# A change to a kernel

A Trainium2 kernel in raw Bass. Each change is traced through the code before it is run; then its result is given, and at the end why.

## The inputs

From the reference program:

~~~python
kernel_name = 'mk_cond_resid_d4_seqx_r8_958dd9'
~~~

The reference program's inputs, by name, type and shape:

~~~text
x: float32 [128, 32, 256]
itok_B_1_198: int32 [128]
itok_Bx257_0_4111: int32 [128, 257]
itok_B_37_3939: int32 [128]
itok_B_0_6: int32 [128]
itok_B_0_7: int32 [128]
fside_8xS_0: float32 [8, 32]
L0_cond_weights: float32 [200, 32, 32]
L1_cond_Wq: float32 [256, 256]
L1_cond_Wk: float32 [128, 256]
L1_cond_Wv: float32 [128, 256]
L1_cond_Wo: float32 [256, 256]
L1_cond_q_norm_scale: float32 [32]
L1_cond_k_norm_scale: float32 [32]
L1_cond_k_blocks: float32 [4112, 4, 16, 32]
L1_cond_v_blocks: float32 [4112, 4, 16, 32]
L2_cond_W: float32 [256, 256]
L2_cond_A: float32 [8, 16, 256]
L2_cond_Bm: float32 [8, 256, 16]
L2_cond_scalings: float32 [8]
L3_cond_weights: float32 [8, 32, 32]
~~~

## The kernel

This version passes the check below. Parts that the changes do not touch are left out, as marked.

~~~python
import numpy as np
import concourse.bass as bass
from concourse import mybir
from contextlib import ExitStack
F32 = mybir.dt.float32
I32 = mybir.dt.int32
ALU = mybir.AluOpType
ACT = mybir.ActivationFunctionType
AX = mybir.AxisListType
P = 128
B, T, D = 128, 32, 256
ROWS = B * T
BPT = P // T
TILES = ROWS // P
G, GSZ, HD = 4, 2, 32
# ... lines 16 to 18 left out
BLK = 16
# ... lines 20 to 27 left out
WS = 3
NW = B * WS
RS = 11
RSP = 12
KEYS = RS * BLK
KC = KEYS // 2
PH = 4
# ... lines 35 to 40 left out
RANK = 16
NAD = P // RANK
# ... lines 43 to 56 left out
def build(nc, a):
    ctx = ExitStack()
    with ctx:
        def sb(name, shape, dt=F32):
            return ctx.enter_context(nc.sbuf_tensor(name, shape, dt))
        def sem(name):
            return ctx.enter_context(nc.semaphore(name))
# ... lines 64 to 73 left out
        writer_keys = dram("writer_keys", [NW])
        block_rows = dram("block_rows", [NW * BLK, 2 * KV])
        block_rows_by_b = block_rows.rearrange("(b j o) e -> j b (o e)", j=WS, o=BLK)
        x1_T = dram("x1_T", [2, P, ROWS])
        q_T = dram("q_T", [GSZ, P, ROWS])
        merged_k = dram("merged_k", [NW, ROW_B])
        merged_v = dram("merged_v", [NW, ROW_B])
        merged_v_by_head = merged_v.rearrange("n (g e) -> (n g) e", g=G)
        k_slots = dram("k_slots", [2, B * RSP], I32)
        v_slots = dram("v_slots", [2, B * G * RSP], I32)
        ident = sb("ident", [P, P])
        wqkv = sb("wqkv", [P, 2, 512])
        woT = sb("woT", [P, GSZ, D])
# ... lines 87 to 89 left out
        head_scale = sb("head_scale", [P, G])
# ... lines 91 to 103 left out
        slot_idx = sb("slot_idx", [P, PH, 2 * 3 + 2 * RSP], I32)
        slot_now = sb("slot_now", [P, 2 * 3 + 2 * RSP], I32)
# ... lines 106 to 108 left out
        w_idx = sb("w_idx", [P, WS], I32)
        idx_cols = sb("idx_cols", [P, 4], I32)
        arena = sb("arena", [P, 25600])
        rows_all = arena[:, 0:12288].rearrange("p (j e) -> p j e", j=WS)
        rows_kv = arena[:, 0:12288].rearrange("p (j o n e) -> p j n o e", j=WS, o=BLK, n=2)
        blk_k = arena[:, 12288:18432].rearrange("p (j e) -> p j e", j=WS)
        blk_v = arena[:, 18432:24576].rearrange("p (j e) -> p j e", j=WS)
        k_raw = arena[:, 0:6144].rearrange("p (u g o d) -> p u g o d", u=3, g=G, o=BLK)
        v_raw = arena[:, 6144:11776]
        kT = arena[:, 11776:17408].rearrange("p (b k) -> p b k", b=PB)
        vK = arena[:, 17408:25600].rearrange("p (c d n) -> p c d n", c=2, d=HD)
        ring = sb("ring", [P, 8032])
        stage = ring[:, 4608:7680]
        wq_n = stage[:, 0:512].rearrange("p (c n) -> p c n", c=2)
        wk_n = stage[:, 512:768]
        wv_n = stage[:, 768:1024]
        wo_n = stage[:, 1024:1536].rearrange("p (c n) -> p c n", c=2)
        w_n = stage[:, 1536:2048].rearrange("p (c n) -> p c n", c=2)
        a_n = stage[:, 2048:2304]
        wo_p = stage[:, 2560:3072].rearrange("p (c h n) -> p c h n", c=2, h=GSZ)
        bm_n = stage[:, 2304:2560].rearrange("p (c n r) -> p c n r", c=2, n=NAD)
        small = sb("small", [P, 3264])
        table = small[:, 0:TP]
        hot_r = small[:, 272:272 + NBLK]
        hot_w = small[:, 544:544 + NBLK]
        iota_row = small[:, 816:816 + NBLK]
        wkey_bc = small[:, 1088:1088 + NW]
        order_bc = small[:, 1472:1472 + NW]
        scrap = small[:, 1856:1856 + NW]
        m_bc = small[:, 2240:2240 + B]
        tmp_bc = small[:, 2368:2368 + B]
        read_blk = small[:, 2496:2496 + RSP]
        read_w = small[:, 2512:2512 + RSP]
        wblk = small[:, 2528:2528 + WS]
        wkey = small[:, 2532:2532 + WS]
        own_w = small[:, 2540:2540 + WS]
        limits = small[:, 2544:2553].rearrange("p (n j) -> p n j", j=WS)
# ... lines 146 to 157 left out
        same_key = small[:, 2880:2880 + NW]
        later_key = small[:, 544:544 + NW]
        table_i = sb("table_i", [P, NBLK], I32)
        kv_bc_i = sb("kv_bc_i", [P, 2, B], I32)
        r_int = sb("r_int", [P, 2 * RSP + 2 * G * RSP], I32)
        n_idx_bc = sb("n_idx_bc", [P, B], I32)
        def cut(at, n):
            return ring[:, at:at + n]
        PAIR = 2 * P
        PAIRS = TILES // 2
        xt = [t.rearrange("p (i d) -> p i d", i=2) for t in (spare[:, 0:512], spare[:, 512:1024], arena[:, 24576:25088], arena[:, 25088:25600])]
        qT_ph = sb("qT_ph", [P, GSZ, PROWS])
# ... lines 170 to 175 left out
        kv_o = [arena[:, 12288 + 512 * s:12800 + 512 * s].rearrange("p (i n) -> p i n", i=2) for s in range(PAIRS)]
        q_o = [cut(5632 + 512 * s, 512).rearrange("p (i n) -> p i n", i=2) for s in range(2)]
        qt = [cut(at, 512).rearrange("p (h r) -> p h r", h=GSZ) for at in (6656, 7168, 1024, 4096)]
# ... lines 179 to 201 left out
        q_bd = [q_area[:, 1024 * s:1024 * s + 1024].rearrange("p (b g n) -> p b g n", b=BPT, g=G) for s in range(2)]
        oT_ph = small[:, 0:GSZ * PROWS].rearrange("p (h r) -> p h r", h=GSZ)
        low = small[:, GSZ * PROWS:GSZ * PROWS + 512]
        bank = [ctx.enter_context(nc.psum_tensor(f"bank{i}", [P, 512], F32)) for i in range(8)]
        names = """weights_in qkv_in const_in table_in kv_in idx_in w0_gath w3_gath w0_eye w3_eye w0_out w3_out w0_in w3_in b3_in
            w0_clear w3_clear row_const tab_const pool_const ident_ready pool_step held wtr_done wtr_moved w_eye dve_pre
            angles_ready act_pre dve_tab keys_out keys_back xt_in0 xt_in1 xt_in2 xt_in3 l0_done x1_ready x1_out0 x1_out1
# ... lines 209 to 215 stand in the diff
            o_moved y_done y_moved lo_done lo_moved x3_done x3_moved l3_done l3_moved out_done0 out_done1""".split()
        S = {n: sem(n) for n in names}
        block = ctx.enter_context(nc.Block())
        def rounds(do, last):
            for r in range(last):
                do(r, r % 4, lambda lo, hi=99: lo <= r < hi)
# ... lines 222 to 228 left out
        wtr = []
        for c in range(2):
            for oc in range(2):
                wtr.append((wq_n[:, oc, c * P:c * P + P],
                            wqkv[:, c, 0:D].rearrange("p (h g d) -> p g h d", h=GSZ, g=G)[:, 2 * oc:2 * oc + 2], True))
            wtr.append((wk_n[:, c * P:c * P + P], wqkv[:, c, D:D + KV], False))
            wtr.append((wv_n[:, c * P:c * P + P], wqkv[:, c, D + KV:D + 2 * KV], False))
        for oc in range(2):
            for h in range(GSZ):
                wtr.append((wo_p[:, oc, h, :],
                            woT[:, h, oc * P:oc * P + P], False))
            for c in range(2):
                wtr.append((w_n[:, oc, c * P:c * P + P], wT[:, c, oc * P:oc * P + P], False))
            wtr.append((a_n[:, oc * P:oc * P + P], aT[:, oc, :], False))
# ... lines 243 to 249 stand in the diff
                             (kv_col[:, 0:1], a["itok_B_37_3939"].rearrange("(b o) -> b o", o=1))):
                sp.dma_start(dst, src).then_inc(S["table_in"], 16)
            lens = a["itok_B_37_3939"].rearrange("(o b) -> o b", o=1)
            sp.dma_start(kv_bc_i[:, 0, :], lens.broadcast_to([P, B])).then_inc(S["kv_in"], 16)
# ... lines 254 to 259 stand in the diff
                        sp.wait_ge(S["l0_done"], r - 3)
                    sp.dma_start(xt[s4], x_rows[PAIR * r:PAIR * r + PAIR, :].rearrange("(i p) d -> p i d", p=P)
                                 ).then_inc(S[f"xt_in{s4}"], 16)
                if on(3, PAIRS + 3):
                    here = r - 3
                    sp.wait_ge(S["x1_ready"], r - 2)
                    sp.dma_start(x1_T.rearrange("c p r -> p c r")[:, :, PAIR * here:PAIR * here + PAIR], x1t[here % 2]
                                 ).then_inc(S[f"x1_out{here % 2}"], 16)
                if r == 3:
                    for dst, src in ((wo_n, a["L1_cond_Wo"].rearrange("(c p) d -> p c d", p=P)),
                                     (w_n, a["L2_cond_W"].rearrange("(c p) d -> p c d", p=P)),
                                     (a_n, a["L2_cond_A"].rearrange("n r d -> (n r) d")),
                                     (bm_n[:, 0], a["L2_cond_Bm"].rearrange("n (c p) r -> c p n r", p=P)[0]),
                                     (bm_n[:, 1], a["L2_cond_Bm"].rearrange("n (c p) r -> c p n r", p=P)[1])):
                        sp.dma_start(dst, src).then_inc(S["weights_in"], 16)
            rounds(a1, PAIRS + 3)
            for s in range(2):
                sp.wait_ge(S[f"x1_out{s}"], 16 * (PAIRS // 2))
            def a2(r, s4, on):
                if on(0, PAIRS):
                    if on(4):
                        sp.wait_ge(S["q_done"], r - 3)
                    elif on(2):
                        sp.wait_ge(S["kv_done"], PAIRS)
                    sp.dma_start(x1q[s4], x1_T.rearrange("c p r -> p c r")[:, :, PAIR * r:PAIR * r + PAIR]
                                 ).then_inc(S[f"x1_in{s4}"], 16)
# ... lines 286 to 297 stand in the diff
                for j in range(BPT):
                    sp.dma_start(w3_bd[T * j:T * j + T, :, T * j:T * j + T],
                                 w3_by_b.rearrange("(i j) (t d) -> j t i d", j=BPT, d=T)[j][:, bass.ds(ph * 8, 8), :]
                                 ).then_inc(S["w3_in"], 16)
            def store(ph, i):
                sp.wait_ge(S["l3_moved"], 8 * ph + i + 1)
                sp.dma_start(out_rows[bass.ds(ph * PROWS + i * P, P), :], o_t[i % 2]).then_inc(S[f"out_done{i % 2}"], 16)
            def load_q(ph, half):
                sp.dma_start(qT_ph[:, :, half * UROWS:(half + 1) * UROWS],
                             q_T.rearrange("h p r -> p h r")[:, :, bass.ds(ph * PROWS + half * UROWS, UROWS)]).then_inc(S[f"q_in{half}"], 16)
            def load_x1(ph, half):
                sp.dma_start(xT_ph[:, :, half * UROWS:(half + 1) * UROWS],
                             x1_T.rearrange("c p r -> p c r")[:, :, bass.ds(ph * PROWS + half * UROWS, UROWS)]
                             ).then_inc(S[f"x1_unit{half}"], 16)
            def phase(ph, later, more):
                if later:
                    sp.wait_ge(S["x3_done"], 8 * ph - 4)
                load_x1(ph, 0)
                if later:
                    for i in range(4, 8):
                        store(ph - 1, i)
                    sp.wait_ge(S["x3_done"], 8 * ph)
                load_x1(ph, 1)
                if later:
                    sp.wait_ge(S["l3_done"], 8 * ph)
                else:
                    sp.wait_ge(S["w3_clear"], 1)
                load_w3(ph)
                if more:
                    sp.wait_ge(S["qbd_ready"], 8 * ph + 4)
# ... lines 328 to 330 left out
                if more:
                    sp.wait_ge(S["qbd_ready"], 8 * ph + 8)
# ... lines 333 to 336 left out
            phases(sp, phase)
            for i in range(4, 8):
                store(PH - 1, i)
            for s in range(2):
                sp.wait_ge(S[f"out_done{s}"], 16 * PH * 4)
        @block.gpsimd
        def _(pool):
# ... lines 344 to 362 left out
            link(g.memset(ident[:, :], 0.0))
            link(g.affine_select(out=ident[:, :], in_=ident[:, :], compare_op=ALU.not_equal, fill=1.0, base=0,
                                 pattern=[[-1, P]], channel_multiplier=1))
            g.engine_nop().then_inc(S["ident_ready"], 1)
            g.iota(order_bc, pattern=[[1, WS], [WS, B]], base=1, channel_multiplier=0,
                   allow_small_or_imprecise_dtypes=True).then_inc(S["row_const"], 1)
            g.iota(own_w, pattern=[[1, WS]], base=1, channel_multiplier=WS,
                   allow_small_or_imprecise_dtypes=True).then_inc(S["row_const"], 1)
# ... lines 371 to 377 stand in the diff
            g.indirect_dma_start(gathered[:, 1, :], None, a["L3_cond_weights"].rearrange("s c d -> s (c d)"),
                                 bass.IndirectOffsetOnAxis(ap=idx_cols[:, 1:2], axis=0),
                                 bounds_check=7, oob_is_err=False).then_inc(S["w3_gath"], 16)
# ... lines 381 to 392 stand in the diff
                g.tensor_tensor(w_n[:, oc, oc * P:oc * P + P], w_n[:, oc, oc * P:oc * P + P], ident[:, :], op=ALU.add
                                ).then_inc(S["w_eye"], 1)
                for h in range(GSZ):
                    g.tensor_copy(wo_p[:, oc, h, :].rearrange("p (g d) -> p g d", g=G),
                                  wo_n[:, oc, :].rearrange("p (g h d) -> p g h d", g=G, h=GSZ)[:, :, h, :]).then_inc(S["w_eye"], 1)
            pool.wait_ge(S["w3_gath"], 32)
            for j in range(BPT):
                m = mask_wide[T * j:T * j + T, :]
                link(g.memset(m, 0.0))
                link(g.affine_select(out=m, in_=m, compare_op=ALU.is_ge, fill=NEG, base=OFFS,
                                     pattern=[[-1, KEYS + OFFS]], channel_multiplier=1))
# ... lines 404 to 410 stand in the diff
                for i in range(2):
                    g.indirect_dma_start(block_rows, bass.IndirectOffsetOnAxis(ap=row_idx[:, 2 * r + i:2 * r + i + 1], axis=0),
                                         kv_o[r][:, i, :], None, bounds_check=NW * BLK - 1, oob_is_err=False
                                         ).then_inc(S["rows_out"], 16)
                if r == 0:
                    link(g.memset(head_scale[:, :], SCALE))
                    link(g.affine_select(out=head_scale[:, :], in_=head_scale[:, :], compare_op=ALU.is_ge, fill=0.0, base=0,
                                         pattern=[[-T, BPT]], channel_multiplier=1))
                    link(g.affine_select(out=head_scale[:, :], in_=head_scale[:, :], compare_op=ALU.is_ge, fill=0.0, base=T - 1,
# ... lines 420 to 428 stand in the diff
                              rows_kv[:, j, 1, :, :].rearrange("p o (g d) -> p g o d", g=G)).then_inc(S["v_spread"], 1)
                pool.wait_ge(S["v_spread"], j + 1)
                pool.dma_start(merged_v.rearrange("(b j) e -> j b e", j=WS)[j], blk_v[:, j, :]).then_inc(S["merged_v_out"], 16)
            pool.wait_ge(S["slots_back"], 64)
            pool.wait_ge(S["k_spread"], WS)
            def gather(n, i):
                done = ("orig_in", "merged_in")[n]
                if i < 3:
                    g.indirect_dma_start(k_raw[:, i].rearrange("p g o d -> p (g o d)"), None, (k_by_block, merged_k)[n],
                                         bass.IndirectOffsetOnAxis(ap=slot_now[:, 3 * n + i:3 * n + i + 1], axis=0),
                                         bounds_check=(CACHE, NW)[n] - 1, oob_is_err=False).then_inc(S[done], 16)
                else:
                    r = i - 3
                    c = 6 + RSP * n + r
                    g.indirect_dma_start(v_raw[:, ROW_G * r:ROW_G * (r + 1)], None, (v_by_head, merged_v_by_head)[n],
                                         bass.IndirectOffsetOnAxis(ap=slot_now[:, c:c + 1], axis=0),
                                         bounds_check=(CACHE, NW)[n] * G - 1, oob_is_err=False).then_inc(S[done], 16)
            NG = 3 + RS
            g.tensor_copy(slot_now[:, :], slot_idx[:, 0, :]).then_inc(S["slots_now"], 1)
# ... lines 448 to 451 left out
            pool.wait_ge(S["merged_k_out"], 16 * WS)
            pool.wait_ge(S["merged_v_out"], 16 * WS)
            for i in range(NG):
                gather(1, i)
            pool.wait_ge(S["qtr_done"], PAIRS)
            def phase(ph, later, more):
                for b in range(PB + 1):
                    if b < PB:
                        if b >= 8:
                            pool.wait_ge(S["shifted_done"], 2 * (ph * PB + b - 7))
                        elif later:
                            pool.wait_ge(S["shifted_done"], 2 * (ph * PB))
                        at = pool.value_load(mask_at[0:1, bass.ds(ph * PB + b, 1)], min_val=0, max_val=OFFS)
                        g.tensor_tensor(masks[b % 8], mask_wide[:, bass.ds(at, KEYS)],
                                        cols[:, 15:16].broadcast_to([P, KEYS]), op=ALU.add).then_inc(S["mask_ready"], 1)
                    if more and b >= 1:
                        if b == 1:
# ... lines 469 to 471 left out
                            g.tensor_copy(slot_now[:, :], slot_idx[:, bass.ds(ph + 1, 1), :].rearrange("p h e -> p (h e)")
# ... lines 473 to 487 left out
        def _(pe):
# ... lines 489 to 491 left out
            for n in range(NQKV):
                if n >= 4:
                    pe.wait_ge(S["wtr_moved"], n - 3)
                nc.tensor.transpose(bank[n % 4][:, 0:P], wtr[n][0], ident[:, :]).then_inc(S["wtr_done"], 1)
            pe.wait_ge(S["wtr_moved"], NQKV)
            pe.wait_ge(S["w0_in"], 16 * 2 * BPT)
            def a1(r, s4, on):
                s = s4 % 2
                if on(0, PAIRS):
                    if on(2):
                        pe.wait_ge(S["x1_ready"], r - 1)
                    pe.wait_ge(S[f"xt_in{s4}"], 16 + 4 * (r - s4))
                    for i in range(2):
                        for c in range(2):
                            last = mm(bank[s][:, c * PAIR + i * P:c * PAIR + i * P + P], xt[s4][:, i, c * P:c * P + P],
                                      w0_bd[r // 8][:, (2 * r + i) % 16, :], start=True, stop=True)
                    last.then_inc(S["l0_done"], 1)
                if on(1, PAIRS + 1):
                    pe.wait_ge(S["x1_ready"], r)
# ... lines 511 to 513 left out
                    for i in range(2):
                        for c in range(2):
                            last = mm(bank[2 + (r - 1) % 4][:, i * 256:i * 256 + 256], x1t[1 - s][:, c, i * P:i * P + P],
                                      wqkv[:, c, D:2 * D], start=c == 0, stop=c == 1)
                    last.then_inc(S["kv_done"], 1)
                if r == 1:
# ... lines 520 to 532 stand in the diff
                    pe.wait_ge(S[f"x1_in{s4}"], 16 + 4 * (r - s4))
                    if on(4):
                        pe.wait_ge(S["dve_q"], 5 * (r - 4) + 2)
                    else:
                        pe.wait_ge(S["dve_a"], 5 * (PAIRS - 4 + r) + 2)
                        pe.wait_ge(S["v_copied"], PAIRS - 3 + r)
                    for i in range(2):
                        for c in range(2):
                            last = mm(bank[2 + s4][:, i * 256:i * 256 + 256], x1q[s4][:, c, i * P:i * P + P],
                                      wqkv[:, c, 0:D], start=c == 0, stop=c == 1)
                    last.then_inc(S["q_done"], 1)
                if on(2, PAIRS + 2):
                    pe.wait_ge(S["q_ready"], r - 1)
                    if on(4):
                        pe.wait_ge(S["qt_ready"], r - 3)
                    elif on(2, 3):
                        pe.wait_ge(S["idx_ready"], BPT)
                    for h in range(GSZ):
                        for i in range(2):
# ... lines 552 to 557 stand in the diff
                r0 = UROWS * half
                what, q = piece
                if what == "y":
                    if q == 0:
# ... lines 562 to 565 left out
                    for h in range(GSZ):
                        last = mm(bank[5 + q][:, :], woT[:, h, q * P:q * P + P], oT_ph[:, h, r0:r0 + UROWS],
                                  start=h == 0, stop=h == GSZ - 1)
                    last.then_inc(S["y_done"], 1)
                elif what == "lo":
                    pe.wait_ge(S["y_moved"], 2 * unit + 2)
                    for c in range(2):
                        last = mm(bank[5][:, :], aT[:, c, :], xT_ph[:, c, r0:r0 + UROWS], start=c == 0, stop=c == 1)
                    last.then_inc(S["lo_done"], 1)
                elif what == "x3":
# ... lines 576 to 579 left out
                    for c in range(2):
                        mm(bank[6][:, 0:D], xT_ph[:, c, rr], wT[:, c, :], start=c == 0, stop=False)
                    mm(bank[6][:, 0:D], low[:, q * P:q * P + P], bT[:, :], start=False, stop=True).then_inc(S["x3_done"], 1)
                else:
                    pe.wait_ge(S["x3_moved"], 4 * unit + q + 1)
                    pe.wait_ge(S["w3_in"], 16 * BPT * turn)
                    if q or not first:
                        pe.wait_ge(S["l3_moved"], 4 * unit + q)
                    mm(bank[7][:, 0:D], w3_bd[:, 4 * half + q, :], x3[q % 2], start=True, stop=True).then_inc(S["l3_done"], 1)
            def transpose_keys(ph, u, later):
# ... lines 590 to 593 left out
                for n in range(4 * u, 4 * u + 4):
                    if n >= 2:
                        pe.wait_ge(S[f"ktr_moved{n % 2}"], 6 * ph + n // 2)
                    for o in range(4):
                        last = nc.tensor.transpose(bank[n % 2][:, o * P:o * P + P], k_perm[u % 2][(n % 4) // 2][:, 4 * (n % 2) + o, :], ident[:, :])
                    last.then_inc(S["ktr_done"], 1)
            def phase(ph, later, more):
# ... lines 601 to 603 left out
                for step in range(STEPS):
                    b = step
                    if b < PB:
                        if b % BPT == 0:
                            pe.wait_ge(S["qbd_ready"], 8 * ph + b // BPT + 1)
                        if b >= 2:
                            pe.wait_ge(S["shifted_done"], 2 * (ph * PB + b - 1))
                        elif later:
# ... lines 612 to 666 left out
        def _(dve):
# ... lines 668 to 693 left out
            v.tensor_scalar(wkey[:, 2:3], wkey[:, 2:3], -1.0, None, ALU.add).then_inc(S["dve_tab"], 1)
# ... lines 695 to 720 left out
            dve.wait_ge(S["keys_back"], 16)
# ... lines 722 to 740 left out
            dve.wait_ge(S["key_step"], 4 * WS + 1)
# ... lines 742 to 764 left out
            def match_step(n):
                link(v.scalar_tensor_tensor(scrap, wkey_bc, read_blk[:, n:n + 1], order_bc, ALU.is_equal, ALU.mult))
# ... lines 767 to 769 left out
            def scale_heads(ps, heads, rs, chain):
                v.tensor_tensor(by_head(nrm, heads), ps,
                                rs.rearrange("p (i h) -> p i h", i=2)[:, :, :, None].broadcast_to([P, 2, heads, HD]),
                                op=ALU.mult).then_inc(S[chain], 1)
            def rotate_heads(heads, table, at, chain):
                v.tensor_tensor(by_head(rot_c, heads), by_head(nrm, heads),
                                table[:, 0, at, :][:, :, None, :].broadcast_to([P, 2, heads, HD]), op=ALU.mult).then_inc(S[chain], 1)
                for half in range(2):
                    o, m = half * 16, 16 - half * 16
                    v.tensor_tensor(by_head(rot_s, heads)[:, :, :, o:o + 16], by_head(nrm, heads)[:, :, :, m:m + 16],
                                    table[:, 1, at, o:o + 16][:, :, None, :].broadcast_to([P, 2, heads, 16]), op=ALU.mult
                                    ).then_inc(S[chain], 1)
            def a1(r, s4, on):
                s = s4 % 2
                if on(1, PAIRS + 1):
                    dve.wait_ge(S["sq_done"], r)
                    v.reduce_sum(ssum[1 - s][:, 0:2 * G], sq[1 - s][:, 0:2 * KV].rearrange("p (h d) -> p h d", d=HD), axis=AX.X
                                 ).then_inc(S["ms_done"], 1)
                if on(2, PAIRS + 2):
# ... lines 789 to 792 left out
                    v.reciprocal(rstd[s][:, 0:2 * G], rtmp[s][:, 0:2 * G]).then_inc(S["dve_a"], 1)
                if r == 2:
                    dve.wait_ge(S["idx_turned"], 1)
                    for j in range(BPT):
                        v.tensor_copy(row_idx[T * j:T * j + T, :], bank[7][0:T, j:B:BPT]).then_inc(S["idx_ready"], 1)
# ... lines 798 to 800 left out
                if on(2, PAIRS + 2):
                    dve.wait_ge(S["dve_a"], base + 1)
                    ps = bank[2 + (s4 - 2) % 4][:, :].rearrange("p (i h d) -> p i h d", i=2, d=HD)
                    scale_heads(ps[:, :, 0:G, :], G, rstd[s][:, 0:2 * G], "dve_a")
                    dve.wait_ge(S["dve_a"], base + 2)
                    rotate_heads(G, tables, slice(2 * r - 4, 2 * r - 2), "dve_a")
                if on(6):
                    match_step(r - 6)
# ... lines 809 to 815 stand in the diff
            link(v.tensor_scalar(idx_cols[:, 3:4], kv_col[:, 1:2], 4, None, ALU.logical_shift_right))
            link(v.tensor_copy(cols[:, 2:3], idx_cols[:, 3:4]))
            link(v.tensor_scalar(adapt[:, :], n_idx_bc[:, :], cols[:, 2:3], cols[:, 0:1], ALU.is_equal, ALU.mult))
            link(v.tensor_scalar(r_hit, read_w, 0.5, None, ALU.is_gt))
# ... lines 820 to 822 left out
            for n, t in enumerate((r_a, r_b)):
                link(v.tensor_copy(r_int[:, RSP * n:RSP * n + RSP].rearrange("p (q u) -> p q u", u=3),
                                   t.rearrange("p (u q) -> p q u", u=3)))
                for g in range(G):
                    link(v.tensor_scalar(r_int[:, 24 + 48 * n + RSP * g:24 + 48 * n + RSP * g + RSP], t, float(G), float(g),
                                         ALU.mult, ALU.add))
            v.engine_nop().then_inc(S["dve_tab"], 1)
            def a2(r, s4, on):
                s = s4 % 2
                if on(1, PAIRS + 1):
                    dve.wait_ge(S["qsq_done"], r)
                    v.reduce_sum(ssum[1 - s][:, 0:2 * H], sq[1 - s].rearrange("p (h d) -> p h d", d=HD), axis=AX.X
                                 ).then_inc(S["qms_done"], 1)
                if on(2, PAIRS + 2):
                    base = 5 * (r - 2)
                    dve.wait_ge(S["qsqrt_done"], r - 1)
                    if on(3):
                        dve.wait_ge(S["q_ready"], r - 2)
                    else:
                        dve.wait_ge(S["rows_ready"], PAIRS)
                    v.reciprocal(rstd[s], rtmp[s]).then_inc(S["dve_q"], 1)
                    dve.wait_ge(S["dve_q"], base + 1)
                    ps = bank[2 + (s4 - 2) % 4][:, :].rearrange("p (i h d) -> p i h d", i=2, d=HD)
                    scale_heads(ps, H, rstd[s], "dve_q")
                    dve.wait_ge(S["dve_q"], base + 2)
                    rotate_heads(H, q_tables, slice(2 * r - 4, 2 * r - 2), "dve_q")
                    dve.wait_ge(S["dve_q"], base + 5)
                    if on(4):
                        dve.wait_ge(S["qtr_done"], r - 3)
                    v.tensor_tensor(q_o[s].rearrange("p i n -> p (i n)"), rot_c, rot_s, op=ALU.add).then_inc(S["q_ready"], 1)
            rounds(a2, PAIRS + 2)
            def finish(w, piece, first):
# ... lines 855 to 857 left out
                if what == "y":
                    dve.wait_ge(S[f"x1_unit{half}"], 16 * turn)
                    dve.wait_ge(S["y_done"], 2 * unit + q + 1)
                    v.tensor_tensor(xT_ph[:, q, r0:r0 + UROWS], bank[5 + q][:, :], xT_ph[:, q, r0:r0 + UROWS],
                                    op=ALU.add).then_inc(S["y_moved"], 1)
                elif what == "lo":
# ... lines 864 to 866 left out
                    v.tensor_tensor(low[:, :].rearrange("p (b t) -> p b t", t=T),
                                    bank[5][:, :].rearrange("p (b t) -> p b t", t=T),
                                    adapt[:, bass.ds(batch0, 16)][:, :, None].broadcast_to([P, 16, T]),
# ... lines 870 to 879 left out
            def move_keys(ph, u, later):
# ... lines 881 to 883 left out
                for o4 in (1, 3):
                    n = 4 * u + o4
                    dve.wait_ge(S["ktr_done"], 12 * ph + n + 1)
                    v.tensor_copy(
                        kT[:, :, u * 64:u * 64 + 16 * q].rearrange("p b (r o) -> p b r o", o=BLK)[:, :, :, 4 * o4:4 * o4 + 4],
                        bank[n % 2][:, :].rearrange("p (o b r) -> p b r o", o=4, r=4)[:, :, 0:q, :]).then_inc(S["ktr_moved1"], 1)
            def expand(ph, q4):
                if q4 % 4 == 0:
                    dve.wait_ge(S[f"q_in{q4 // 4}"], 16 * (ph + 1))
                if q4 >= 2:
                    dve.wait_ge(S["s_done"], ph * PB + BPT * (q4 - 1))
# ... lines 895 to 900 left out
            def phase(ph, later, more):
                for step in range(STEPS + 1):
# ... lines 903 to 917 left out
                    if step < len(VTR):
                        for n in range(sum(VTR[:step]), sum(VTR[:step + 1])):
                            if n % 2:
# ... lines 921 to 924 left out
                                v.tensor_copy(vK[0:KC, c, 4 * d4:4 * d4 + 4, :].rearrange("p d n -> p (d n)"), bank[2 + n % 3][0:KC, :]
                                              ).then_inc(S["vtr_moved1"], 1)
                    b = step - 1
                    if 0 <= b < PB:
# ... lines 929 to 933 left out
                        elif later:
# ... lines 935 to 939 left out
                    if b >= 0 and b % 8 == 7:
# ... lines 941 to 944 left out
                        v.tensor_copy(oT_ph[:, :, 256 * i8:256 * i8 + 256].rearrange("p h (b t) -> p b h t", b=8),
                                      bank[4][:, :].rearrange("p (b h t) -> p b h t", b=8, h=GSZ)).then_inc(S["o_moved"], 1)
# ... lines 947 to 967 left out
        def _(act):
            s_ = nc.scalar
            for n, name in enumerate(("itok_B_1_198", "itok_B_0_7")):
                act.dma_start(idx_cols[:, n:n + 1], a[name].rearrange("(b o) -> b o", o=1)).then_inc(S["idx_in"], 16)
            ones = lambda n: a[n].rearrange("(o d) -> o d", o=1)
            act.dma_start(gain[:, 0, :], ones("L1_cond_q_norm_scale").broadcast_to([P, HD])).then_inc(S["const_in"], 16)
            act.dma_start(gain[:, 1, :], ones("L1_cond_k_norm_scale").broadcast_to([P, HD])).then_inc(S["const_in"], 16)
            act.dma_start(n_idx_bc[:, :], ones("itok_B_0_6").broadcast_to([P, B])).then_inc(S["const_in"], 16)
            act.dma_start(cols[:, 0:1], a["L2_cond_scalings"].rearrange("(n o) -> n o", o=1)[:, None, :].broadcast_to([NAD, RANK, 1])
                          ).then_inc(S["const_in"], 16)
            act.wait_ge(S["w0_gath"], 16)
# ... lines 979 to 994 stand in the diff
            for half in range(2):
                s_.activation(tables[:, 0, :, 16 * half:16 * half + 16], turn_c, ACT.Sin).then_inc(S["act_pre"], 1)
            def move_weight(n):
                _, dst, by_head = wtr[n]
                act.wait_ge(S["wtr_done"], n + 1)
                src = bank[n % (4 if n < NQKV else 2)][:, 0:P]
                if by_head:
                    s_.activation(dst, src.rearrange("p (g h d) -> p g h d", g=2, h=2), ACT.Copy).then_inc(S["wtr_moved"], 1)
                else:
                    s_.activation(dst, src, ACT.Copy).then_inc(S["wtr_moved"], 1)
            for n in range(NQKV):
                move_weight(n)
            act.wait_ge(S["w3_gath"], 32)
            s_.activation(gathered[:, 1, 0::T + 1], gathered[:, 1, 0::T + 1], ACT.Identity, bias=1.0).then_inc(S["w3_eye"], 1)
            act.wait_ge(S["w3_eye"], 1)
            act.dma_start(w3_by_b, gathered[:, 1, :]).then_inc(S["w3_out"], 16)
            act.dma_start(b3_by_b, gathered_b).then_inc(S["w3_out"], 16)
            def a1(r, s4, on):
                s = s4 % 2
# ... lines 1014 to 1020 stand in the diff
                        act.wait_ge(S["dve_a"], 5 * (r - 4) + 1)
                    s_.activation(rtmp[s][:, 0:2 * G], ssum[s][:, 0:2 * G], ACT.Sqrt, scale=1.0 / HD, bias=eps_t[:, 0:1]
                                  ).then_inc(S["sqrt_done"], 1)
                if on(0, PAIRS):
# ... lines 1025 to 1028 left out
                    elif on(0, 1):
                        act.wait_ge(S["w3_out"], 32)
                    s_.activation(x1t[s].rearrange("p c r -> p (c r)"), bank[s][:, :], ACT.Copy).then_inc(S["x1_ready"], 1)
                if on(1, PAIRS + 1):
                    act.wait_ge(S["kv_done"], r)
                    if on(3):
                        act.wait_ge(S["ms_done"], r - 2)
                    ps = bank[2 + (s4 - 1) % 4][:, :].rearrange("p (i n) -> p i n", i=2)
# ... lines 1037 to 1057 stand in the diff
                              rows_kv[:, j, 0, :, :].rearrange("p o (g d) -> p g o d", g=G), ACT.Copy).then_inc(S["k_spread"], 1)
                act.wait_ge(S["k_spread"], j + 1)
# ... lines 1060 to 1069 stand in the diff
                    act.wait_ge(S["qms_done"], r - 1)
                    if on(4):
                        act.wait_ge(S["dve_q"], 5 * (r - 4) + 1)
                    else:
                        act.wait_ge(S["dve_a"], 5 * PAIRS)
                    s_.activation(rtmp[s], ssum[s], ACT.Sqrt, scale=1.0 / HD, bias=eps_t[:, 0:1]).then_inc(S["qsqrt_done"], 1)
                if on(0, PAIRS):
                    act.wait_ge(S["q_done"], r + 1)
                    if on(2):
                        act.wait_ge(S["qms_done"], r - 1)
# ... lines 1080 to 1092 stand in the diff
                what, q = piece
                if what == "x3":
                    act.wait_ge(S["x3_done"], 4 * unit + q + 1)
                    if q > 1 or not first:
                        act.wait_ge(S["l3_done"], 4 * unit + q - 1)
                    s_.activation(x3[q % 2], bank[6][:, 0:D], ACT.Copy).then_inc(S["x3_moved"], 1)
                elif what == "l3":
# ... lines 1100 to 1102 left out
                    s_.activation(o_t[q % 2], bank[7][:, 0:D], ACT.Identity, bias=b3_all[:, bass.ds(q0 + q, 1)]
                                  ).then_inc(S["l3_moved"], 1)
            def sort_keys(ph, u, later):
# ... lines 1106 to 1111 left out
                s_.activation(k_perm[u % 2][1].rearrange("p o (g d) -> p o g d", g=G),
                     k_raw[:, u, :, 8:16, :].rearrange("p g o d -> p o g d"), ACT.Copy).then_inc(S["k_sorted0"], 1)
            def move_keys(ph, u, later):
# ... lines 1115 to 1117 left out
                for o4 in (0, 2):
                    n = 4 * u + o4
                    act.wait_ge(S["ktr_done"], 12 * ph + n + 1)
                    s_.activation(
                        kT[:, :, u * 64:u * 64 + 16 * q].rearrange("p b (r o) -> p b r o", o=BLK)[:, :, :, 4 * o4:4 * o4 + 4],
                        bank[n % 2][:, :].rearrange("p (o b r) -> p b r o", o=4, r=4)[:, :, 0:q, :], ACT.Copy).then_inc(S["ktr_moved0"], 1)
            def phase(ph, later, more):
                for step in range(STEPS + 1):
# ... lines 1126 to 1129 left out
                    if step < len(VTR):
                        for n in range(sum(VTR[:step]), sum(VTR[:step + 1])):
                            if n % 2 == 0:
# ... lines 1133 to 1136 left out
                                s_.activation(vK[0:KC, c, 4 * d4:4 * d4 + 4, :].rearrange("p d n -> p (d n)"), bank[2 + n % 3][0:KC, :],
                                              ACT.Copy).then_inc(S["vtr_moved0"], 1)
                    b = step
                    if b < PB:
                        if b >= PR:
                            act.wait_ge(S["norm_done"], 2 * (ph * PB + b - PR + 1))
                        for j in range(2):
                            act.wait_ge(S["shifted_done"], 2 * (ph * PB + b) + j + 1)
                            s_.activation(probs[b % PR][:, j, :], shifted[b % 3][:, j, :], ACT.Exp, scale=-1.0,
# ... lines 1146 to 1148 left out
                    if 0 <= b < PB:
# ... lines 1150 to 1154 left out
                        s_.activation(pT[b % 2][0:KC, :], bank[2 + b % 2][0:KC, :], ACT.Copy).then_inc(S["pt_moved"], 1)
# ... lines 1156 to 1187 left out
~~~

## The check

Each version is built for the chip and then run in the instruction-level simulator with its race detector on. The run must end, and the outputs must be finite and agree with the reference within bounds. A version can fail by a data race, a semaphore race, a deadlock, NaN or inf, wrong values, a read of memory that it has not written, or a refusal by the build. The simulator fills memory that was never written with NaN and refuses most reads of bytes that still belong to an earlier tile. The race detector takes semaphore waits and drains, with what follows from them, as order. Queue order serves between TensorE's matmuls and transposes, except in the row-tile case below; on another engine it does not order a compute instruction's write after an earlier compute instruction's read, whatever the distance. It also counts as data races, when nothing orders them, two engines on one PSUM bank and 32-partition quadrant, reads included; two matmuls from different row tiles of one tiling mode into one bank and quadrant; and two Pool instructions in which different Q7 cores both read or both write the same 16 partitions, the cores being counted from each operand's start partition. A wait on an engine's compute instruction covers its earlier compute instructions. Most reads of SBUF or PSUM bytes last written under another tensor's name are refused, padding included.

## Change 1, to the kernel above

~~~diff
--- before.py
+++ after.py
@@ -209,7 +209,7 @@
             kv_done sq_done ms_done sqrt_done v_copied dve_a rows_ready reader_step rows_out
             key_step idx_sent idx_turned idx_ready base_sorted base_out rows_in0 rows_in1 rows_in2 k_spread v_spread
             x1_in0 x1_in1 x1_in2 x1_in3 q_done qsq_done
-            qms_done qsqrt_done dve_q q_ready qtr_done qt_ready qt_out0 qt_out1 qt_out2 qt_out3 blk_in0 blk_in1 blk_in2
+            qms_done qsqrt_done dve_q q_ready qtr_done qt_ready qt_out0 qt_out1 qt_out2 qt_out3 blk_in0 blk_in2
             merged_k_out merged_v_out slots_out slots_back q_in0 q_in1 x1_unit0 x1_unit1
             orig_in merged_in slots_now k_sorted0 k_sorted1 ktr_done ktr_moved0 ktr_moved1 vtr_done vtr_moved0
             vtr_moved1 qbd_ready mask_ready s_done shifted_done exp_done inv_done norm_done pt_done pt_moved av_done
@@ -243,7 +243,9 @@
             wtr.append((bm_n[:, oc].rearrange("p n r -> p (n r)"), bT[:, oc * P:oc * P + P], False))
         NWT = len(wtr)
         NQKV = 8
-        SPREAD_AT = 7
+        BASE = (0, 2)
+        SPREAD_AT = 5
+        WTR_AT = 3
         @block.sync
         def _(sp):
             for dst, src in ((table_i[:, :], a["itok_Bx257_0_4111"]),
@@ -254,6 +256,10 @@
             for dst, src in ((wq_n, a["L1_cond_Wq"].rearrange("(c p) d -> p c d", p=P)),
                              (wk_n, a["L1_cond_Wk"]), (wv_n, a["L1_cond_Wv"])):
                 sp.dma_start(dst, src).then_inc(S["qkv_in"], 16)
+            sp.wait_ge(S["dve_tab"], 1)
+            sp.dma_start(writer_keys.rearrange("(j b) -> b j", j=WS), wkey, allow_slow_non_contiguous=True).then_inc(S["keys_out"], 16)
+            sp.wait_ge(S["keys_out"], 16)
+            sp.dma_start(wkey_bc, writer_keys.rearrange("(o w) -> o w", o=1).broadcast_to([P, NW])).then_inc(S["keys_back"], 16)
             def a1(r, s4, on):
                 if on(0, PAIRS):
                     if on(4):
@@ -286,12 +292,12 @@
                 if r == 3:
                     sp.wait_ge(S["w3_out"], 32)
                     sp.dma_start(b3_all[:, :], b3_by_b.rearrange("(i j) d -> (j d) i", j=BPT), allow_slow_non_contiguous=True).then_inc(S["b3_in"], 16)
-                if on(5, PAIRS + 5):
-                    here = r - 5
-                    sp.wait_ge(S["qt_ready"], r - 4)
+                if on(6, PAIRS + 6):
+                    here = r - 6
+                    sp.wait_ge(S["qt_ready"], r - 5)
                     sp.dma_start(q_T.rearrange("h p r -> p h r")[:, :, PAIR * here:PAIR * here + PAIR], qt[here % 4]
                                  ).then_inc(S[f"qt_out{here % 4}"], 16)
-            rounds(a2, PAIRS + 5)
+            rounds(a2, PAIRS + 6)
             for s in range(4):
                 sp.wait_ge(S[f"qt_out{s}"], 16 * (PAIRS // 4))
             def load_w3(ph):
@@ -371,7 +377,8 @@
             g.iota(t_io, pattern=[[1, T]], base=0, channel_multiplier=0,
                    allow_small_or_imprecise_dtypes=True).then_inc(S["row_const"], 1)
             pool.wait_ge(S["dve_tab"], 1)
-            for j in range(WS):
+            pool.wait_ge(S["w0_in"], 16 * 2 * BPT)
+            for j in BASE:
                 for dst, src in ((blk_k, k_by_block), (blk_v, v_by_block)):
                     g.indirect_dma_start(dst[:, j, :], None, src, bass.IndirectOffsetOnAxis(ap=w_idx[:, j:j + 1], axis=0),
                                          bounds_check=CACHE - 1, oob_is_err=False).then_inc(S[f"blk_in{j}"], 16)
@@ -381,12 +388,12 @@
             g.indirect_dma_start(gathered_b, None, a["fside_8xS_0"],
                                  bass.IndirectOffsetOnAxis(ap=idx_cols[:, 1:2], axis=0),
                                  bounds_check=7, oob_is_err=False).then_inc(S["w3_gath"], 16)
-            for j in range(WS):
+            for i, j in enumerate(BASE):
                 pool.wait_ge(S[f"blk_in{j}"], 32)
                 for n, blk in enumerate((blk_k, blk_v)):
                     g.tensor_copy(rows_kv[:, j, n, :, :].rearrange("p o (g d) -> p o g d", g=G),
                                   blk[:, j, :].rearrange("p (g o d) -> p o g d", g=G, o=BLK)).then_inc(S["base_sorted"], 1)
-                pool.wait_ge(S["base_sorted"], 2 * j + 2)
+                pool.wait_ge(S["base_sorted"], 2 * i + 2)
                 pool.dma_start(block_rows_by_b[j], rows_all[:, j, :]).then_inc(S["base_out"], 16)
             pool.wait_ge(S["weights_in"], 16 * 5)
             for oc in range(2):
@@ -404,7 +411,7 @@
                 link(g.affine_select(out=m, in_=m, compare_op=ALU.is_ge, fill=NEG, base=WINDOW - 1 - OFFS,
                                      pattern=[[1, KEYS + OFFS]], channel_multiplier=-1))
             pool.wait_ge(S["idx_ready"], BPT)
-            pool.wait_ge(S["base_out"], 16 * WS)
+            pool.wait_ge(S["base_out"], 16 * len(BASE))
             for r in range(PAIRS):
                 pool.wait_ge(S["rows_ready"], r + 1)
                 pool.wait_ge(S["v_copied"], r + 1)
@@ -420,9 +427,20 @@
                                          pattern=[[T, BPT]], channel_multiplier=-1))
                     g.memset(cols[:, 15:16], 0.0).then_inc(S["pool_const"], 1)
                     g.memset(w3_bd[:, :, :], 0.0).then_inc(S["w3_clear"], 1)
+            pool.wait_ge(S["dve_tab"], 2)
+            for n in range(2):
+                pool.dma_start(k_slots[n].rearrange("(b e) -> b e", e=RSP), r_int[:, RSP * n:RSP * n + RSP]).then_inc(S["slots_out"], 16)
+                pool.dma_start(v_slots[n].rearrange("(b e) -> b e", e=G * RSP),
+                               r_int[:, 24 + 48 * n:24 + 48 * n + 48]).then_inc(S["slots_out"], 16)
             pool.wait_ge(S["rows_out"], 16 * TILES)
             for j in range(WS):
                 pool.dma_start(rows_all[:, j, :], block_rows_by_b[j]).then_inc(S[f"rows_in{j}"], 16)
+            pool.wait_ge(S["slots_out"], 64)
+            for n in range(2):
+                pool.dma_start(slot_idx[:, :, 3 * n:3 * n + 3],
+                               k_slots[n].rearrange("(h p u) -> p h u", p=P, u=3)).then_inc(S["slots_back"], 16)
+                pool.dma_start(slot_idx[:, :, 6 + RSP * n:6 + RSP * n + RSP],
+                               v_slots[n].rearrange("(h p r) -> p h r", p=P, r=RSP)).then_inc(S["slots_back"], 16)
             for j in range(WS):
                 pool.wait_ge(S[f"rows_in{j}"], 16)
                 g.tensor_copy(blk_v[:, j, :].rearrange("p (g o d) -> p g o d", g=G, o=BLK),
@@ -520,13 +538,6 @@
                     pe.wait_ge(S["idx_sent"], 1)
                     nc.tensor.transpose(bank[7][0:T, 0:B], row_to, ident[:, :]).then_inc(S["idx_turned"], 1)
             rounds(a1, PAIRS + 1)
-            pe.wait_ge(S["weights_in"], 16 * 5)
-            pe.wait_ge(S["w_eye"], 6)
-            pe.wait_ge(S["x1_ready"], PAIRS)
-            for n in range(NQKV, NWT):
-                if n >= NQKV + 2:
-                    pe.wait_ge(S["wtr_moved"], n - 1)
-                nc.tensor.transpose(bank[n % 2][:, 0:P], wtr[n][0], ident[:, :]).then_inc(S["wtr_done"], 1)
             def a2(r, s4, on):
                 s = s4 % 2
                 if on(0, PAIRS):
@@ -552,6 +563,15 @@
                             last = nc.tensor.transpose(bank[6 + s][:, h * PAIR + i * P:h * PAIR + i * P + P],
                                                        q_o[s][:, i, h * P:h * P + P], ident[:, :])
                     last.then_inc(S["qtr_done"], 1)
+                n = NQKV + r - WTR_AT
+                if NQKV <= n < NWT:
+                    if n == NQKV:
+                        pe.wait_ge(S["weights_in"], 16 * 5)
+                        pe.wait_ge(S["w_eye"], 6)
+                        pe.wait_ge(S["x1_ready"], PAIRS)
+                    else:
+                        pe.wait_ge(S["wtr_moved"], n - 1)
+                    nc.tensor.transpose(bank[n % 2][:, 0:P], wtr[n][0], ident[:, :]).then_inc(S["wtr_done"], 1)
             rounds(a2, PAIRS + 2)
             def finish(w, piece, first):
                 unit, half, turn = w
@@ -809,7 +829,7 @@
                 if on(2, PAIRS + 2):
                     dve.wait_ge(S["dve_a"], base + 5)
                     if r == 2:
-                        dve.wait_ge(S["base_sorted"], 2 * WS)
+                        dve.wait_ge(S["base_sorted"], 2 * len(BASE))
                     v.tensor_tensor(kv_o[r - 2][:, :, 0:KV], rot_c[:, 0:2 * KV].rearrange("p (i n) -> p i n", i=2),
                                     rot_s[:, 0:2 * KV].rearrange("p (i n) -> p i n", i=2), op=ALU.add).then_inc(S["rows_ready"], 1)
             rounds(a1, PAIRS + 2)
@@ -979,16 +999,12 @@
             s_.activation(gathered[:, 0, 0::T + 1], gathered[:, 0, 0::T + 1], ACT.Identity, bias=1.0).then_inc(S["w0_eye"], 1)
             act.wait_ge(S["w0_eye"], 1)
             act.dma_start(w0_by_b, gathered[:, 0, :]).then_inc(S["w0_out"], 16)
-            act.wait_ge(S["dve_tab"], 1)
-            act.dma_start(writer_keys.rearrange("(j b) -> b j", j=WS), wkey, allow_slow_non_contiguous=True).then_inc(S["keys_out"], 16)
             act.wait_ge(S["w0_out"], 16)
             act.wait_ge(S["w0_clear"], 2)
             for j in range(BPT):
                 for h in range(2):
                     act.dma_start(w0_bd[h][T * j:T * j + T, :, T * j:T * j + T],
                                   w0_by_b.rearrange("(h i j) (t d) -> h j t i d", j=BPT, h=2, d=T)[h, j]).then_inc(S["w0_in"], 16)
-            act.wait_ge(S["keys_out"], 16)
-            act.dma_start(wkey_bc, writer_keys.rearrange("(o w) -> o w", o=1).broadcast_to([P, NW])).then_inc(S["keys_back"], 16)
             act.wait_ge(S["angles_ready"], 2)
             s_.activation(tables[:, 1, :, 0:16], turn_b, ACT.Sin, scale=-1.0).then_inc(S["act_pre"], 1)
             s_.activation(tables[:, 1, :, 16:32], turn_b, ACT.Sin).then_inc(S["act_pre"], 1)
@@ -1014,7 +1030,7 @@
                 if on(2, PAIRS + 2):
                     ps = bank[2 + (s4 - 2) % 4][:, :].rearrange("p (i n) -> p i n", i=2)
                     if r == 2:
-                        act.wait_ge(S["base_sorted"], 2 * WS)
+                        act.wait_ge(S["base_sorted"], 2 * len(BASE))
                     s_.activation(kv_o[r - 2][:, :, KV:2 * KV], ps[:, :, KV:2 * KV], ACT.Copy).then_inc(S["v_copied"], 1)
                     act.wait_ge(S["ms_done"], r - 1)
                     if on(4):
@@ -1037,21 +1053,6 @@
                     s_.activation(sq[1 - s][:, 0:2 * KV].rearrange("p (i n) -> p i n", i=2), ps[:, :, 0:KV], ACT.Square
                                   ).then_inc(S["sq_done"], 1)
             rounds(a1, PAIRS + 2)
-            for n in range(NQKV, NWT):
-                move_weight(n)
-            def slots_out():
-                act.wait_ge(S["dve_tab"], 2)
-                for n in range(2):
-                    act.dma_start(k_slots[n].rearrange("(b e) -> b e", e=RSP), r_int[:, RSP * n:RSP * n + RSP]).then_inc(S["slots_out"], 16)
-                    act.dma_start(v_slots[n].rearrange("(b e) -> b e", e=G * RSP),
-                                 r_int[:, 24 + 48 * n:24 + 48 * n + 48]).then_inc(S["slots_out"], 16)
-            def slots_back():
-                act.wait_ge(S["slots_out"], 64)
-                for n in range(2):
-                    act.dma_start(slot_idx[:, :, 3 * n:3 * n + 3],
-                                 k_slots[n].rearrange("(h p u) -> p h u", p=P, u=3)).then_inc(S["slots_back"], 16)
-                    act.dma_start(slot_idx[:, :, 6 + RSP * n:6 + RSP * n + RSP],
-                                 v_slots[n].rearrange("(h p r) -> p h r", p=P, r=RSP)).then_inc(S["slots_back"], 16)
             def spread_keys(j):
                 act.wait_ge(S[f"rows_in{j}"], 16)
                 s_.activation(blk_k[:, j, :].rearrange("p (g o d) -> p g o d", g=G, o=BLK),
@@ -1060,10 +1061,6 @@
                 act.dma_start(merged_k.rearrange("(b j) e -> j b e", j=WS)[j], blk_k[:, j, :]).then_inc(S["merged_k_out"], 16)
             def a2(r, s4, on):
                 s = s4 % 2
-                if r == 1:
-                    slots_out()
-                if r == 2:
-                    slots_back()
                 if SPREAD_AT <= r < SPREAD_AT + WS:
                     spread_keys(r - SPREAD_AT)
                 if on(2, PAIRS + 2):
@@ -1080,13 +1077,15 @@
                     else:
                         act.wait_ge(S["ms_done"], PAIRS)
                     s_.activation(sq[s], bank[2 + s4][:, :], ACT.Square).then_inc(S["qsq_done"], 1)
-                if on(2, PAIRS + 2):
-                    act.wait_ge(S["qtr_done"], r - 1)
-                    here = (s4 - 2) % 4
-                    if on(6):
-                        act.wait_ge(S[f"qt_out{here}"], 4 * (r - 2 - here))
-                    s_.activation(qt[here].rearrange("p h r -> p (h r)"), bank[6 + s][:, :], ACT.Copy).then_inc(S["qt_ready"], 1)
-            rounds(a2, PAIRS + 2)
+                if on(3, PAIRS + 3):
+                    act.wait_ge(S["qtr_done"], r - 2)
+                    here = (s4 - 3) % 4
+                    if on(7):
+                        act.wait_ge(S[f"qt_out{here}"], 4 * (r - 3 - here))
+                    s_.activation(qt[here].rearrange("p h r -> p (h r)"), bank[7 - s][:, :], ACT.Copy).then_inc(S["qt_ready"], 1)
+                if NQKV <= NQKV + r - WTR_AT - 1 < NWT:
+                    move_weight(NQKV + r - WTR_AT - 1)
+            rounds(a2, PAIRS + 3)
             act.wait_ge(S["b3_in"], 16)
             def finish(w, piece, first):
                 unit, q0 = w
~~~

### Trace

1. Hunks in order, no judgement.
- Names: `blk_in1` goes.
- Constants: `BASE = (0, 2)`, `SPREAD_AT = 5`, `WTR_AT = 3`.
- SP: sends `wkey` to `writer_keys` and reads back `wkey_bc` (`dve_tab`, `keys_out`, `keys_back`).
- SP a2: the `qt` stores move from r-5 to r-6; 22 rounds.
- Pool: new wait on `w0_in` 128; base gathers, sorts and stores only for j = 0, 2; `base_sorted` tops at 4, `base_out` at 32.
- Pool: takes over the slot DMAs (`slots_out`, `slots_back`).
- PE: the block of transposes n = 8..19 before a2 goes; one per a2 round from r = 3, into bank n%2.
- DVE and ACT: the `base_sorted` wait becomes 4.
- ACT: key DMAs, the `move_weight` loop and the slot helpers go; the `qt` copy runs one round later from `bank[7 - s]`; `move_weight` follows in the rounds.

2. SP key hunk. DVE raises `dve_tab` with its last `wkey` instruction. SP waits for 1, stores, waits `keys_out` 16, loads, and DVE waits `keys_back` 16. The DRAM round trip is closed by `sp.wait_ge(S["keys_out"], 16)`.

3. Pool's wait on `w0_in` 128: BPT is 4, with two DMAs for each j, so 8 × 16 = 128. ACT issues these after `w0_gath`, `w0_out` and `w0_clear`. The Pool gather behind `w0_gath` and the writer of `w0_clear` are in left-out lines; the printed part shows no cycle.

4. BASE. `block_rows` has 48 rows per batch. If a batch's 32 tokens start at offset s in 0..15 and go to its own slots, they cover s..s+31, which includes 16..31, so j = 1 needs no base. Would tokens be sent elsewhere when two batches hold the same key? `same_key` and `later_key` suggest it, and then a j = 1 slot could stay unwritten before `rows_in1` reads it. The lines forming `row_to` are left out, so this remains a possible fault only.

5. Slot DMAs on Pool: `dve_tab` 2 precedes the stores, and `slots_out` 64 = 4 × 16 precedes the loads. Pool later waits `slots_back` 64. DVE raises 2 before its a2 and does not need `rows_in` for that. Sound.

6. The `qt` copy. At r = 3, s = 1, `bank[7 - s]` is bank 6, which PE filled in round 2 (s = 0). At r = 4 it is bank 7, filled in round 3. PE's next write to bank 6, in round 4, waits `qt_ready` 1, raised by ACT in round 3. At r = 7, here = 0 and the wait is `qt_out0` 16, raised by SP's round 6. At the last, r = 18, ACT waits `qtr_done` 16, PE's round 17. Banks and counts agree.

7. PE weight transposes: NWT = 8 + 12 = 20. n = r + 5, so r = 3 gives 8 and r = 14 gives 19. ACT moves n = r + 4, so r = 4 gives 8 and r = 15 gives 19. For n = 10 the wait is `wtr_moved` 9, so bank 0 has been emptied of n = 8. Banks 0 and 1 are otherwise free in a2, where q uses 2..5 and the q transposes 6 and 7. PE round r's `wtr_moved` wait needs ACT only up to round r-1 here, so it closes no cycle.

8. Are the transpose sources still intact? They used to be read before a2; now they are read during it. Addresses in `ring`, with `stage` starting at 4608:
- `wo_n` 5632..6144
- `w_n` 6144..6656
- `a_n` 6656..6912
- `bm_n` 6912..7168
- `wo_p` 7168..7680

The a2 buffers are `q_o` at `cut(5632 + 512 * s, 512)`, so `q_o[0]` is 5632..6144 and `q_o[1]` is 6144..6656. `qt[0]` is 6656..7168 and `qt[1]` is 7168..7680. Each lies exactly over weights staged for these transposes.

9. Order of the accesses, first for `wo_p`. The entries are n = 8, 9 from `wo_p[:, 0, h]` at 7168..7296 and 7296..7424. PE reads n = 8 at the end of round 3 and n = 9 at the end of round 4. ACT writes `qt[1]`, 7168..7680, in its round 4: here = (0 - 3) % 4 = 1. Before that write ACT waits `q_done` 5, raised in PE round 4 before its transposes, and `qtr_done` 2, raised in PE round 3. The `q_done` wait covers n = 8, an earlier PE instruction. It does not cover n = 9, which follows both q parts of round 4.

10. Can something else order n = 9? In the other direction, n = 9 waits `wtr_moved` 8, met since a1, and round 4 waited `q_ready` 3 and `qt_ready` 1. That `qt_ready` is ACT's round 3; the `qt[1]` copy is the second increment. ACT's `move_weight(8)` comes after the copy and waits only `wtr_done` 9, which is n = 8. So ACT's write of 7296..7424 and PE's read of it have no edge either way: an SBUF data race on printed lines.

11. The remaining overlaps. DVE writes `q_o[1]` over `w_n` in round 3, while PE reads `w_n` at n = 10 in round 5. PE's `q_ready` 4 orders that read after the overwrite, so it takes q data for W: wrong values. The `a_n` entry n = 12, in round 7, likewise follows ACT's write of `qt[0]` in round 3. Also, the waits on `weights_in` 80 and `w_eye` 6 now sit at the end of PE round 3. DVE's round 2 write to `q_o[0]` has no printed edge from Pool's reads of `wo_n`; DVE's round 3 write to `q_o[1]` has none from Pool's identity addition. Left-out DVE lines could order these, but they cannot order step 10.

12. Weighing. The deleted block of transposes before a2 kept the staged weights live only until a2 began, and the new schedule reads them under `q_o` and `qt`. The n = 9 read against ACT's `qt[1]` copy is unordered on every schedule and comes at round 4. The overwritten `w_n` and `a_n` would also give wrong numbers, but those show only at the output comparison. The unwritten j = 1 slot is possible and met later, at the spreads. The forecast is a data race in the `ring` buffer.

Verdict before the run: it fails with a data race (chance of passing: 3 in 100).

### Result

The version failed with a data race.

~~~text
RaceCondition: Single-core race (core 0)
WRITE(ring) without proper synchronization with prior op READ(ring) which is Pool instruction #48, but this WRITE is only synchronized with Pool instructions through #45.
Prior Instruction I-467 :  PL TensorCopy out=[dt.float32@ring_set+7168:[[8032, 128], [1, 128]]] in=[dt.float32@ring_set+5632:[[8032, 128], [64, 4], [1, 32]]]  update:S[w_eye]++1
Current Instruction I-6321 : DVE TensorTensor wait:S[dve_q]>=5 out=[dt.float32@ring_set+5632:[[8032, 128], [1, 512]]] in=[dt.float32@ring_set+4608:[[8032, 128], [1, 512]], dt.float32@ring_set+5120:[[8032, 128], [1, 512]]] op=AluOpType.add  update:S[q_ready]++1
~~~

## Trying a fix

Step 11 found it: Pool's I-467 (#48) reads `wo_n` at ring 5632, which DVE's I-6321 overwrites as `q_o[0]`, covered only through #45. Steps 8-10 give the siblings. All five late weights need separate storage; dropping base j = 1 freed arena 20480..22528, until its `blk_v` spread.

~~~diff
--- before.py
+++ after.py
@@ -123,9 +123,10 @@
         wk_n = stage[:, 512:768]
         wv_n = stage[:, 768:1024]
-        wo_n = stage[:, 1024:1536].rearrange("p (c n) -> p c n", c=2)
-        w_n = stage[:, 1536:2048].rearrange("p (c n) -> p c n", c=2)
-        a_n = stage[:, 2048:2304]
-        wo_p = stage[:, 2560:3072].rearrange("p (c h n) -> p c h n", c=2, h=GSZ)
-        bm_n = stage[:, 2304:2560].rearrange("p (c n r) -> p c n r", c=2, n=NAD)
+        late_stage = arena[:, 20480:22528]
+        wo_n = late_stage[:, 0:512].rearrange("p (c n) -> p c n", c=2)
+        w_n = late_stage[:, 512:1024].rearrange("p (c n) -> p c n", c=2)
+        a_n = late_stage[:, 1024:1280]
+        wo_p = late_stage[:, 1536:2048].rearrange("p (c h n) -> p c h n", c=2, h=GSZ)
+        bm_n = late_stage[:, 1280:1536].rearrange("p (c n r) -> p c n r", c=2, n=NAD)
         small = sb("small", [P, 3264])
         table = small[:, 0:TP]
@@ -444,4 +445,6 @@
             for j in range(WS):
                 pool.wait_ge(S[f"rows_in{j}"], 16)
+                if j == 1:
+                    pool.wait_ge(S["wtr_done"], NWT)
                 g.tensor_copy(blk_v[:, j, :].rearrange("p (g o d) -> p g o d", g=G, o=BLK),
                               rows_kv[:, j, 1, :, :].rearrange("p o (g d) -> p g o d", g=G)).then_inc(S["v_spread"], 1)
~~~

The five arrays take 512 + 512 + 256 + 256 + 512 = 2048 columns, exactly the idle `blk_v` slot, away from `q_o` and `qt`. Pool's wait for `wtr_done` 20 keeps its spread behind every read; PE's path to 20 needs no `v_spread`, so no cycle shows. The remaining risks are a left-out alias of that slot and an unwritten j = 1 row from step 4. Both seem less likely than a pass. Chance of passing: 77 in 100.

The patched version produced NaN or inf.

~~~text
NonfiniteError: block_rows has 180224 nan elements, 34.375%
~~~

### A second try, on top of the first

The ring race is gone; the fault that it hid, suspected in step 4, now shows. The message's 180224 elements at 34.375% make an access of 524288, the size of one `block_rows_by_b[j]` read: 128 × 16 × 256. Slots j = 0 and 2 are stored whole, so the access is j = 1; 180224 / 4096 equals 44 whole slots. `BASE = (0, 2)` left them unwritten, likely where tokens went elsewhere through the left-out `row_to`. That tuple is therefore the fault. Filler values could cure the NaN, but only original data are right for any reader. Base j = 1 and its `blk_in1` return; all counts follow `len(BASE)`. As its `blk_v` slot also holds the late weights, SP must wait for `base_sorted` 6 before loading them.

~~~diff
--- before.py
+++ after.py
@@ -211,5 +211,5 @@
             key_step idx_sent idx_turned idx_ready base_sorted base_out rows_in0 rows_in1 rows_in2 k_spread v_spread
             x1_in0 x1_in1 x1_in2 x1_in3 q_done qsq_done
-            qms_done qsqrt_done dve_q q_ready qtr_done qt_ready qt_out0 qt_out1 qt_out2 qt_out3 blk_in0 blk_in2
+            qms_done qsqrt_done dve_q q_ready qtr_done qt_ready qt_out0 qt_out1 qt_out2 qt_out3 blk_in0 blk_in1 blk_in2
             merged_k_out merged_v_out slots_out slots_back q_in0 q_in1 x1_unit0 x1_unit1
             orig_in merged_in slots_now k_sorted0 k_sorted1 ktr_done ktr_moved0 ktr_moved1 vtr_done vtr_moved0
@@ -245,5 +245,5 @@
         NWT = len(wtr)
         NQKV = 8
-        BASE = (0, 2)
+        BASE = (0, 1, 2)
         SPREAD_AT = 5
         WTR_AT = 3
@@ -274,4 +274,5 @@
                                  ).then_inc(S[f"x1_out{here % 2}"], 16)
                 if r == 3:
+                    sp.wait_ge(S["base_sorted"], 2 * len(BASE))
                     for dst, src in ((wo_n, a["L1_cond_Wo"].rearrange("(c p) d -> p c d", p=P)),
                                      (w_n, a["L2_cond_W"].rearrange("(c p) d -> p c d", p=P)),
~~~

All three slots of each batch are stored before the token scatters, as in the passing kernel, so `rows_in1` reads written rows. Pool reaches `base_sorted` 6 without any SP round, so SP's wait closes no cycle; it orders both gather and sort of j = 1 before the weights land. The spread transposes, new key and slot queues stay. A left-out alias or an ordering lost with a moved wait remains the risk. Chance of passing: 84 in 100.

The patched version passed the check.

The runs confirm that the ring race is gone and that block 1 must hold written rows before its load; the patched version was not run on a chip. The patch cures both faults, but gives up the skipped j = 1 base, and Pool's spreads of j = 1 and 2 now wait for PE's round 14. SP's wait was not tested alone. "only original data are right for any reader" is unproven; the part played by `row_to` was a guess.

## Why change 1 failed

The first rule, from the check, is that a write needs a semaphore path from another engine's earlier read. In the passing kernel PE waited for `w_eye` in full before a2, so each `q_done`, and through it DVE's a2 work, followed Pool's copies.

The second rule, also the check's, is that a read must meet written memory. There the stores of all `WS` base blocks, covered by `base_out`, filled `block_rows` whether or not tokens came.

A chip would be harmed. The Trainium skill's architecture page says that engines synchronize only through semaphores. By the code, n = 16 reads `w_n` in PE round 11, after DVE's round 7 write of `q_o[1]`. That write waits `qtr_done` 4 from PE round 5, later than `w_eye`, so the weights are overwritten on any schedule (not run).

The trace in hindsight. The forecast was right. Steps 8 and 11 found the real overlap: `q_o` and `qt` over the staged weights, with the `w_eye` wait now late.

The pair ranked first, n = 9 against ACT's `qt[1]` copy, was not the one reported. Step 12 placed the first fault where it "comes at round 4", but the reported `q_o[0]` write is already due in round 2; step 11 had named it and left it open on unseen DVE lines. The message settles that doubt.

Step 11's "so it takes q data for W" at n = 10 holds, but through DVE's round 5 write of `q_o[1]`, not the round 3 write it names, which has no shown order after Pool's identity addition. The round 5 write waits `qsqrt_done` 4, which ACT raises after `move_weight(8)` and so after PE's waits on `weights_in` and `w_eye`; PE's `q_ready` 4 then puts n = 10 after that write. Step 11's "likewise" for n = 12 holds through ACT's round 3 write of `qt[0]`, which PE's `qt_ready` 1 puts before the n = 12 read; ACT's round 7 write is unordered against that read. Step 12's "those show only at the output comparison" is false: these unordered accesses are themselves data races.

Step 4's possible fault was real: the first try's run met NaN in `block_rows`, so the condition under which it said "so j = 1 needs no base" was not met. How tokens missed those slots still rests on left-out lines. Step 12 placed that fault "at the spreads", but it is due at the `rows_in1` load before them. The patched version fills block 1 again and lacks the n = 9 race and the overwrites.

To carry over. When a block of reads of staged data moves into a later loop, list every buffer that overlays the staging area. Find which of its writers relied on the waits that moved with the block, starting with the first round that writes there. When a change drops a fill because later writes should cover it, check that each slot is really written before it is read whole.
